# A change to a kernel

A Trainium2 kernel in raw Bass. Each change is traced through the code before it is run; then its result is given, and at the end why.

## The kernel

This version passes the check below. Parts that the changes do not touch are left out, as marked.

~~~python
from contextlib import ExitStack
import numpy as np
import concourse.bass as bass
from concourse import mybir
F32 = mybir.dt.float32
F16 = mybir.dt.float16
BF16 = mybir.dt.bfloat16
I32 = mybir.dt.int32
U32 = mybir.dt.uint32
ALU = mybir.AluOpType
ACT = mybir.ActivationFunctionType
AX = mybir.AxisListType
P = 128
EPS = 1e-5
def at_least(eng, sem, count):
    if isinstance(count, int) and count <= 0:
        return
    eng.wait_ge(sem, count)
def lm_tower(nc, x, table, proj, Wq, bq, Wk, bk, Wv, bv, Wg, bg, We, be, W1, b1, W2, b2, Wp, bp, gamma, beta, out):
    B, S = x.shape
    VOCAB, RANK = table.shape
    D = proj.shape[0]
    G, E = We.shape[0], We.shape[2]
    H = W1.shape[3]
    NT = B * S // P
    TOKENS = NT * P
    CB = S // P
    DR = D - P
    D1 = D + 1
    R1 = RANK + 1
    DL = D + 4 * (1 + G)
    EX = G * E
    K = 2
    HC = H // P
    C = 1 + G
    SLOTS = 4
    ROUNDS = -(-(K * TOKENS // P + EX - 1) // SLOTS)
    ST = ROUNDS * SLOTS
    STP = ST + 2 * SLOTS
    GROUP = 8
    LOAD1, LOAD2 = 48, 16
    DG = D // DR
    BUSY = 9
    LATE = 3
    EARLY = (B - LATE) * CB
    FULL = K * TOKENS // P // SLOTS
    AHEAD = (FULL + 1) * SLOTS - 1
    assert (CB, RANK, K) == (2, 64, 2) and HC * P == H and S == CB * P
    ROW = 2 * D
    HB = HC // 2
    x_rows = nc.dram_tensor("x_rows", [TOKENS, ROW], F32).ap()
    y_rows = nc.dram_tensor("y_rows", [K * TOKENS + SLOTS * P, D], F32).ap()
    with ExitStack() as ctx:
        def sb(name, shape, dt=F32):
            return ctx.enter_context(nc.sbuf_tensor(name, shape, dt))
        def sem(name):
            return ctx.enter_context(nc.semaphore(name))
        diff = sb("diff", [P, P])
        ident = sb("ident", [P, P])
        before = sb("before", [P, P], BF16)
        ones = sb("ones", [P, P], BF16)
        lane = sb("lane", [P, P], F16)
        rank4 = sb("rank4", [P, G])
        step_i = sb("step_i", [P, 3], I32)
        step_f = sb("step_f", [P, 2])
        later = sb("later", [P, SLOTS - 1])
        fill = sb("fill", [P, SLOTS - 1])
        carry = sb("carry", [P, EX, NT])
        row_id = sb("row_id", [P, K, NT])
        dump = sb("dump", [P, ROUNDS, SLOTS])
        ids = sb("ids", [P, NT], I32)
        proj_s = sb("proj_s", [D // 2, 2, 2, RANK])
        projT = sb("projT", [P, D])
        PcT = sb("PcT", [P, CB, D])
        PT = sb("PT", [P, CB, DL])
        Pc = sb("Pc", [D // 2, 2, RANK])
        pmean = sb("pmean", [P, 8])
        mean_w = sb("mean_w", [D // 2, D // 2])
        vkq = sb("vkq", [D // 2, 3, 2, D1])
        vkqT = sb("vkqT", [D // 2, 3, 2, D])
        vkqc = sb("vkqc", [D // 2, 3, 2, R1])
        M1T = sb("M1T", [P, R1])
        M2 = sb("M2", [P, DL])
        gates = sb("gates", [D // 2, 2, C, 4])
        gates_c = sb("gates_c", [D // 2, 2, 4 * C])
        gate_b = sb("gate_b", [P, C, 4])
        Wp_m = sb("Wp_m", [P, D])
        Wp_r = sb("Wp_r", [DR + EX + 1, D])
        b2_s = sb("b2_s", [EX, D])
        b2T_m = sb("b2T_m", [P, EX])
        b2T_r = sb("b2T_r", [DR, EX])
        b2p = sb("b2p", [EX, D])
        gam = sb("gam", [P, D])
        bet = sb("bet", [P, D])
        emb = sb("emb", [P, NT, RANK])
        lowT = sb("lowT", [P, B, P])
        h2 = sb("h2", [P, NT, D])
        lh = sb("lh", [P, 2, CB, R1])
        lT = sb("lT", [P, 2, CB * P])
        gram = sb("gram", [P, 2, R1])
        gv = sb("gv", [P, 2, DL])
        bb = sb("bb", [P, 2, DL])
        x2 = sb("x2", [P, NT, D])
        raw = sb("raw", [P, NT, 4 * C])
        mu2, rs2 = sb("mu2", [P, NT]), sb("rs2", [P, NT])
        stats = sb("stats", [P, 2, CB, 6])
        mv = sb("mv", [P, 3 + LATE, CB, 2])
        ve = sb("ve", [P, 3 + LATE, CB])
        sd = sb("sd", [P, 3 + LATE, CB])
        rs = sb("rs", [P, 3 + LATE, CB])
        tn = sb("tn", [P, 3 + LATE, CB])
        lg = sb("lg", [P, NT * C, 4])
        runs_known, steps_known, pos_step = (sem(n) for n in ("runs_known", "steps_known", "pos_step"))
        rows_done = sem("rows_done")
        hot_own, hot_row = sem("hot_own"), sem("hot_row")
        experts_counted, experts_mm, tokens_known = (sem(n) for n in (
            "experts_counted", "experts_mm", "tokens_known"))
        lx = sb("lx", [P, NT * C, 4])
        r4 = sb("r4", [P, NT * C])
        pr = sb("pr", [P, NT, C, 4])
        pmax = sb("pmax", [P, NT, C])
        first = sb("first", [P, NT, C, 4])
        pr_v, first_v = (a[:, :, :, :].rearrange("p i c e -> p (i c) e") for a in (pr, first))
        pmax_v = pmax[:, :, :].rearrange("p i c -> p (i c)")
        key = sb("key", [P, NT * C, 4])
        kmax = sb("kmax", [P, NT * C])
        pg2 = sb("pg2", [P, NT, G])
        second = sb("second", [P, NT, G])
        gmax2 = sb("gmax2", [P, NT])
        sel = sb("sel", [P, K, NT, EX])
        both = sb("both", [P, NT, EX], BF16)
        wg_ = sb("wg_", [P, NT, G])
        wk = sb("wk", [P, K, NT])
        upto = sb("upto", [P, EX, NT])
        count_i = sb("count_i", [P, 2, EX], I32)
        tiles_e = sb("tiles_e", [P, EX])
        end_e = sb("end_e", [P, EX])
        unit = sb("unit", [P, EX])
        base_e = sb("base_e", [P, EX])
        run_i = sb("run_i", [P, 2, SLOTS - 1], I32)
        run = sb("run", [P, SLOTS - 1])
        run_end = sb("run_end", [P, SLOTS - 1])
        run_step = sb("run_step", [P, SLOTS - 1])
        skipped = sb("skipped", [P, SLOTS - 1])
        tile_of = sb("tile_of", [P, 1])
        beyond = sb("beyond", [P, SLOTS - 1, K * NT])
        moved = sb("moved", [P, K * NT])
        slot_h = sb("slot_h", [P, K * NT], F16)
        step_h = sb("step_h", [P, K * NT], F16)
        rows_h = sb("rows_h", [P, K * NT], F16)
        past = sb("past", [P, EX])
        expert_f = sb("expert_f", [P, 1])
        expert = sb("expert", [1, STP], I32)
        tiles_used = sb("tiles_used", [1, 1], I32)
        steps_loaded = sb("steps_loaded", [1, 1], I32)
        place = sb("place", [P, NT, EX])
        placed = sb("placed", [P, K, NT, EX])
        slot_f = sb("slot_f", [P, K * NT])
        slot_i = sb("slot_i", [P, K * NT], I32)
        slot_t = sb("slot_t", [P, 2, K * NT], I32)
        slot_p = sb("slot_p", [P, 2, K * NT])
        inv = sb("inv", [P, 4, ST])
        token_of = sb("token_of", [P, STP], I32)
        dest_of = sb("dest_of", [P, ST], I32)
        mixw = sb("mixw", [P, NT, D + EX + 1])
        wsel = sb("wsel", [P, NT, EX])
        xg = [sb(f"xg{u}", [P, ROW]) for u in range(SLOTS)]
        xs = [sb(f"xs{u}", [P, DG, P]) for u in range(2)]
        W1_s = [sb(f"W1_s{u}", [P, DG, H // 2]) for u in range(SLOTS)]
        b1_s = [sb(f"b1_s{u}", [P, HC]) for u in range(SLOTS)]
        W2_s = [sb(f"W2_s{u}", [P, HC, D]) for u in range(SLOTS)]
        hT = [sb(f"hT{u}", [P, H]) for u in range(2)]
        yo = [sb(f"yo{u}", [P, D]) for u in range(SLOTS)]
        ys = sb("ys", [P, K, NT, D])
        room = ys[:, 0, :, :].rearrange("p i d -> p (i d)").bitcast(F16)
        hot_lane = room[:, 0:K * NT * P].rearrange("p (m l) -> p m l", l=P)
        hot_tile = room[:, K * NT * P:K * NT * (P + ST)].rearrange("p (m t) -> p m t", t=ST)
        stats_w = sb("stats_w", [P, 2, 8])
        ss3, ve3, sd3_s, rs3, tn3 = (sb(n, [P, NT]) for n in ("ss3", "ve3", "sd3_s", "rs3", "tn3"))
        mixT_m = sb("mixT_m", [P, 2, P])
        mixT_r = sb("mixT_r", [DR + EX + 1, 2, P])
        idle = sb("idle", [P, 8])
        warm = sb("warm", [P, P])
        fin = ys[:, 0, :, :]
        pA = [ctx.enter_context(nc.psum_tensor(f"pA{u}", [P, 1024], F32)) for u in range(2)]
        pX = [ctx.enter_context(nc.psum_tensor(f"pX{u}", [P, 512], F32)) for u in range(2)]
        pY = [ctx.enter_context(nc.psum_tensor(f"pY{u}", [P, 512], F32)) for u in range(2)]
        def units(v, j):
            return pA[v][:, 512 * (j // HB) + j % HB * P:512 * (j // HB) + (j % HB + 1) * P]
        ps_low = pX[1][:, 0:P]
        ps_hc = pA[0][:, 512:512 + CB * D].rearrange("p (c d) -> p c d", c=CB)
        ps_lT = pA[1][0:R1, 0:CB * P]
        ps_g = pX[0][0:R1, 0:R1]
        ps_v = pX[0][0:R1, P:P + DL]
        ps_b = pY[0][0:R1, 0:DL]
        ps_o = pY[1][:, 0:CB * DL].rearrange("p (c d) -> p c d", c=CB)
        ps_pr = pA[1][:, 0:D]
        ps_mean = pA[1][0:D // 2, 512:512 + RANK]
        ps_w = [ps[0:D // 2, 0:2 * D].rearrange("p (b n) -> p b n", b=2) for ps in (pX[0], pY[0], pY[1])]
        ps_m2 = pY[1][0:RANK, 0:D]
        ps_vkqc = pY[0][0:D // 2, 0:6 * RANK].rearrange("p (m a r) -> p m a r", m=3, a=2)
        ps_gmean = pA[1][0:D // 2, 512 + P:512 + P + 4 * C]
        ps_M2g, ps_PTg = pA[1][0:R1, 512 + 2 * P:512 + 2 * P + 4 * C], pA[1][:, 512 + 3 * P:512 + 3 * P + 4 * C]
        ps_m1 = pY[1][0:R1, 0:R1]
        ps_2m, ps_2r = pY[0][:, D:D + EX], pY[0][0:DR, D + EX:D + 2 * EX]
        ps_2p = pY[1][0:EX, 0:D]
        ps_rank = pX[0][:, 0:NT * EX].rearrange("p (i e) -> p i e", e=EX)
        ps_tot = pX[1][:, 0:NT * EX].rearrange("p (e i) -> p e i", e=EX)
        ps_inv = pY[0][:, 0:ST]
        ps_expert_row = pY[1][0:1, 0:P]
        ps_experts = pY[1][0:1, 0:STP]
        def ps_y(i):
            banks = [pY[0], pY[1], pA[0][:, 0:512], pA[0][:, 512:1024], pA[1][:, 0:512], pA[1][:, 512:1024]]
            return banks[i // 2 % 6][:, i % 2 * D:(i % 2 + 1) * D]
        GROUPS = [(0, 4), (4, 8), (8, 12), (12, 14), (14, 16)]
        ROOT_AT = {hi + 4: (g, lo, hi) for g, (lo, hi) in enumerate(GROUPS)}
        ids_in = sem("ids_in")
        gathered = [sem(f"gathered{b}") for b in range(B)]
        proj_in, vkq_in, gate_in, tail_in, b2_in, b2p_in = (sem(n) for n in (
            "proj_in", "vkq_in", "gate_in", "tail_in", "b2_in", "b2p_in"))
        consts, idle_set, warm_set = sem("consts"), sem("idle_set"), sem("warm_set")
        dve_done = sem("dve_done")
        masks = sem("masks")
        zeros, PT_done = sem("zeros"), sem("PT_done")
        projT_mm, projT_ev, mean_mm, PcT_done, Pc_done = (sem(n) for n in (
            "projT_mm", "projT_ev", "mean_mm", "PcT_done", "Pc_done"))
        vkqT_mm, vkqT_ev, M2_mm, M2_ev, kq_mm, kq_ev, M1_mm, M1_ev, kq_bias = (sem(n) for n in (
            "vkqT_mm", "vkqT_ev", "M2_mm", "M2_ev", "kq_mm", "kq_ev", "M1_mm", "M1_ev", "kq_bias"))
        b2T_mm, b2T_ev, b2p_mm, b2p_ev = (sem(n) for n in ("b2T_mm", "b2T_ev", "b2p_mm", "b2p_ev"))
        low_mm, low_ev = sem("low_mm"), sem("low_ev")
        h_mm, h_read, l_done = sem("h_mm"), sem("h_read"), sem("l_done")
        var12, sd12 = sem("var12"), sem("sd12")
        lT_mm, lT_ev = sem("lT_mm"), sem("lT_ev")
        gram_mm, gram_ev = sem("gram_mm"), sem("gram_ev")
        gv_mm, gv_ev = sem("gv_mm"), sem("gv_ev")
        bb_mm, bb_ev = sem("bb_mm"), sem("bb_ev")
        att_mm, h2_ev, x2_done = sem("att_mm"), sem("h2_ev"), sem("x2_done")
        x2_out = sem("x2_out")
        norm2 = sem("norm2")
        gate_b_in, gmean_mm, gates_done, gates_mm = (sem(n) for n in ("gate_b_in", "gmean_mm", "gates_done", "gates_mm"))
        lg_ready, lg_exp = sem("lg_ready"), sem("lg_exp")
        picked, counted = sem("picked"), sem("counted")
        hot, inv_mm, routed, pool_done, slots_known, ends_known, experts_known, proj_twice = (sem(n) for n in (
            "hot", "inv_mm", "routed", "pool_done", "slots_known", "ends_known", "experts_known", "proj_twice"))
        resid = sem("resid")
        pool_passed = sem("pool_passed")
        tok_in = [sem(f"tok_in{u}") for u in range(SLOTS)]
        w1_in = [sem(f"w1_in{u}") for u in range(SLOTS)]
        w2_in = [sem(f"w2_in{u}") for u in range(SLOTS)]
        sent = [sem(f"sent{u}") for u in range(SLOTS)]
        xs_mm, xs_ev, up_mm, gelu_done, down_mm, y_ev = (sem(n) for n in (
            "xs_mm", "xs_ev", "up_mm", "gelu_done", "down_mm", "y_ev"))
        moe_done, y_half, pe_passed = sem("moe_done"), sem("y_half"), sem("pe_passed")
        ys_in = [sem(f"ys_in{b}") for b in range(B)]
        y1w, mix_done, mixT_mm, mixT_ev, proj_mm, fin_done, fin_out = (sem(n) for n in (
            "y1w", "mix_done", "mixT_mm", "mixT_ev", "proj_mm", "fin_done", "fin_out"))
        var3, sd3, squared, z_done, centred = (sem(n) for n in ("var3", "sd3", "squared", "z_done", "centred"))
        W1_e = W1.rearrange("g e d h -> (g e) d h")
        b1_e = b1.rearrange("g e h -> (g e) h")
        W2_e = W2.rearrange("g e (j p) d -> (g e) p j d", p=P)
        x_store = x_rows.rearrange("(p i) d -> p i d", i=NT)
        y_load = y_rows[0:K * TOKENS, :].rearrange("(k p i) d -> k p i d", k=K, i=NT)
        out_b = out.rearrange("b (p c) d -> b p c d", c=CB)
        STEPS = B + 3
        def stage(s, off):
            return 0 <= s - off < B
        def norms(s):
            return slice(0, 2 if stage(s, 3) else 1) if s < B else slice(3, 3 + LATE)
        def tiles_in_use(eng):
            eng.wait_ge(experts_known, 1)
            return eng.value_load(tiles_used[0:1, 0:1], min_val=FULL * SLOTS, max_val=ST)
        block = ctx.enter_context(nc.Block())
        @block.sync
        def _(sp):
            with nc.allow_non_contiguous_dma(reason="small weights and ids"):
                sp.dma_start(ids[:, :].rearrange("p (b c) -> p b c", c=CB),
                             x.rearrange("b (p c) -> p b c", c=CB)).then_inc(ids_in, 16)
                sp.dma_start(proj_s[:, :, 0, :], proj.rearrange("(p a) r -> p a r", a=2)).then_inc(proj_in, 16)
                for n, (w, b) in enumerate(((Wv, bv), (Wk, bk), (Wq, bq))):
                    sp.dma_start(vkq[:, n, :, 0:D], w.rearrange("(p a) d -> p a d", a=2)).then_inc(vkq_in, 16)
                for n, b in enumerate((bv, bk, bq)):
                    sp.dma_start(vkq[:, n, :, D:D1], b.rearrange("(p a o) -> p a o", a=2, o=1)).then_inc(vkq_in, 16)
                sp.wait_ge(zeros, 1)
                sp.dma_start(M2[RANK:R1, 0:D], bv.rearrange("(a d) -> a d", a=1)).then_inc(vkq_in, 16)
                we = We.rearrange("g d e -> d g e")
                sp.dma_start(gates[:, :, 0, :], Wg.rearrange("(p a) e -> p a e", a=2)).then_inc(gate_in, 16)
                for a in range(2):
                    sp.dma_start(gates[:, a, 1:C, :], we.rearrange("(p a) g e -> a p g e", a=2)[a]).then_inc(gate_in, 16)
                sp.dma_start(gate_b[:, 0, :], bg.partition_broadcast(P)).then_inc(gate_b_in, 16)
                sp.dma_start(gate_b[:, 1:C, :], be.partition_broadcast(P)).then_inc(gate_b_in, 16)
                sp.dma_start(b2_s[:, :], b2.rearrange("g e d -> (g e) d")).then_inc(b2_in, 16)
                sp.dma_start(Wp_m[:, :], Wp[0:P, :]).then_inc(b2_in, 16)
                sp.dma_start(Wp_r[0:DR, :], Wp[P:D, :]).then_inc(b2_in, 16)
                sp.dma_start(Wp_r[DR + EX:DR + EX + 1, :], bp.rearrange("(a d) -> a d", a=1)).then_inc(tail_in, 16)
                sp.dma_start(gam[:, :], gamma.partition_broadcast(P)).then_inc(tail_in, 16)
                sp.dma_start(bet[:, :], beta.partition_broadcast(P)).then_inc(tail_in, 16)
            for b in range(B):
                sp.wait_ge(x2_done, b + 1)
                rows = slice(CB * b, CB * b + CB)
                for twin in range(2):
                    sp.dma_start(x_store[:, rows, :].rearrange("p i (g n f) -> p i g n f", g=DG, n=2)[:, :, :, twin, :],
                                 x2[:, rows, :].rearrange("p i (g f) -> p i g f", g=DG)).then_inc(x2_out, 16)
            sp.wait_ge(b2p_ev, 1)
            sp.dma_start(Wp_r[DR:DR + EX, :], b2p[:, :]).then_inc(b2p_in, 16)
            sp.wait_ge(experts_known, 1)
            sp.wait_ge(runs_known, 1)
            def load(t, u):
                e = sp.value_load(expert[0:1, bass.ds(t, 1)], min_val=0, max_val=EX - 1)
                for n in range(2):
                    sp.dma_start(W1_s[u][n * DR:(n + 1) * DR, :, :], W1_e[bass.ds(e, 1), :, n * H // 2:(n + 1) * H // 2].rearrange(
                        "a (g f) h -> (a f) g h", g=DG)).then_inc(w1_in[u], 16)
                with nc.allow_non_contiguous_dma(reason="one expert's bias in columns"):
                    sp.dma_start(b1_s[u][:, :], b1_e[bass.ds(e, 1), :].rearrange("a (j p) -> p (a j)", p=P)).then_inc(w1_in[u], 16)
                sp.dma_start(W2_s[u][:, :, :], W2_e[bass.ds(e, 1)].rearrange("a p j d -> (a p) j d")).then_inc(w2_in[u], 16)
            for t in range(SLOTS):
                if t == SLOTS - 2:
                    sp.wait_ge(pool_passed, 2)
                load(t, t)
            def renew(t, v):
                new = sp.value_load(expert[0:1, bass.ds(t, 1)], min_val=0, max_val=EX - 1)
                old = sp.value_load(expert[0:1, bass.ds(t - SLOTS, 1)], min_val=0, max_val=EX - 1)
                with sp.If(new != old):
                    load(t, v)
                with sp.Else():
                    sp.sem_inc(w1_in[v], LOAD1)
                    sp.sem_inc(w2_in[v], LOAD2)
            def body(t, u):
                sp.wait_ge(down_mm, t)
                renew(t + SLOTS - 1, (u + SLOTS - 1) % SLOTS)
            for u in range(1, SLOTS):
                body(u, u)
            with sp.Fori(1, FULL) as i:
                for u in range(SLOTS):
                    body(i * SLOTS + u, u)
            used = tiles_in_use(sp)
            with sp.Fori(FULL, ROUNDS) as i:
                for u in range(SLOTS):
                    v = (u + SLOTS - 1) % SLOTS
                    with sp.If(used > i * SLOTS + u + SLOTS - 1):
                        sp.wait_ge(down_mm, i * SLOTS + u)
                        renew(i * SLOTS + u + SLOTS - 1, v)
            loaded = sp.value_load(steps_loaded[0:1, 0:1], min_val=AHEAD, max_val=ST)
            for u in range(SLOTS):
                sp.wait_ge(w1_in[u], (loaded + (SLOTS - 1 - u)) // SLOTS * LOAD1)
            for u in range(SLOTS):
                sp.wait_ge(sent[u], (used + (SLOTS - 1 - u)) // SLOTS * 16)
            sp.sem_inc(moe_done, 1)
            for b in range(B):
                sp.dma_start(ys[:, :, CB * b:CB * b + CB, :].rearrange("p k i d -> p k (i d)"),
                             y_load[:, :, CB * b:CB * b + CB, :].rearrange("k p i d -> p k (i d)")).then_inc(ys_in[b], 16)
            for b in range(B):
                sp.wait_ge(fin_done, b + 1)
                sp.dma_start(out_b[b], fin[:, CB * b:CB * b + CB, :]).then_inc(fin_out, 16)
            sp.wait_ge(fin_out, 16 * B)
        @block.gpsimd
        def _(pool):
            iota = dict(allow_small_or_imprecise_dtypes=True)
            pool.iota(diff[:, :], [[1, P]], base=0, channel_multiplier=-1, **iota).then_inc(consts, 1)
            pool.iota(step_i[:, 0:1], [[0, 1]], base=0, channel_multiplier=1).then_inc(consts, 1)
            pool.wait_ge(ids_in, 16)
            for i in range(NT):
                pool.indirect_dma_start(emb[:, i, :], None, table, bass.IndirectOffsetOnAxis(
                    ap=ids[:, i:i + 1].bitcast(U32), axis=0)).then_inc(gathered[i // CB], 16)
            pool.iota(lane[:, :], [[1, P]], base=0, channel_multiplier=0, **iota).then_inc(consts, 1)
            pool.iota(rank4[:, :], [[-1, G]], base=G, channel_multiplier=0, **iota).then_inc(consts, 1)
            pool.iota(fill[:, :], [[-1, SLOTS - 1]], base=SLOTS - 1, channel_multiplier=0, **iota).then_inc(consts, 1)
            pool.iota(row_id[:, 0, :], [[1, NT]], base=1, channel_multiplier=NT, **iota).then_inc(consts, 1)
            pool.iota(row_id[:, 1, :], [[-1, NT]], base=-1, channel_multiplier=-NT, **iota).then_inc(consts, 1)
            pool.iota(dump[:, :, :], [[0, ROUNDS], [P, SLOTS]], base=K * TOKENS, channel_multiplier=1, **iota).then_inc(consts, 1)
            pool.memset(token_of[:, ST:STP], 0).then_inc(consts, 1)
            for i in range(NT):
                if i % CB == 0:
                    pool.wait_ge(norm2, i // CB + 1)
                ins = pool.tensor_scalar(x2[:, i, 0:D], h2[:, i, :], mu2[:, i:i + 1], rs2[:, i:i + 1], ALU.subtract, ALU.mult)
                if i % CB == CB - 1:
                    ins.then_inc(x2_done, 1)
            pool.wait_ge(ends_known, 1)
            pool.wait_ge(masks, 3)
            pool.wait_ge(runs_known, 1)
            steps = [0]
            def linked(ins):
                steps[0] += 1
                ins.then_inc(pool_done, 1)
                pool.wait_ge(pool_done, steps[0])
            linked(pool.tensor_tensor(skipped[:, :], later[:, :], run[:, :], ALU.mult))
            into = step_f[:, 0:1]
            for k in range(SLOTS - 1):
                linked(pool.tensor_tensor(tile_of[:, :], into, skipped[:, k:k + 1], ALU.add))
                into = tile_of[:, :]
            linked(pool.tensor_tensor(past[:, :], tile_of[:, :].to_broadcast([P, EX]), end_e[:, :], ALU.subtract))
            linked(pool.tensor_scalar(past[:, :], past[:, :], 0.0, None, ALU.is_ge))
            width = EX // 2
            while width:
                into = past[:, 0:width] if width > 1 else expert_f[:, :]
                linked(pool.tensor_tensor(into, past[:, 0:width], past[:, width:2 * width], ALU.add))
                width //= 2
            pool.tensor_scalar(expert_f[:, :], expert_f[:, :], float(EX - 1), None, ALU.min).then_inc(experts_counted, 1)
            pool.tensor_copy(rows_h[:, :], row_id[:, :, :].rearrange("p k i -> p (k i)")).then_inc(rows_done, 1)
            pool.wait_ge(rows_done, 1)
            for q in range(K * NT // GROUP):
                ms = slice(q * GROUP, (q + 1) * GROUP)
                pool.wait_ge(hot_own, q + 1)
                pool.tensor_tensor(hot_tile[:, ms, :], hot_tile[:, ms, :],
                                   rows_h[:, ms].unsqueeze(2).to_broadcast([P, GROUP, ST]), ALU.mult).then_inc(hot_row, 1)
            pool.wait_ge(tokens_known, 1)
            pool.wait_ge(x2_out, 32 * B)
            def gather(t):
                u = t % SLOTS
                at_least(pool, xs_mm, t - SLOTS + 1)
                pool.indirect_dma_start(xg[u][:, :], None, x_rows, bass.IndirectOffsetOnAxis(
                    ap=token_of[:, t:t + 1].bitcast(U32), axis=0)).then_inc(tok_in[u], 16)
            def scatter(t):
                u = t % SLOTS
                pool.wait_ge(y_ev, t + 1)
                pool.indirect_dma_start(y_rows, bass.IndirectOffsetOnAxis(
                    ap=dest_of[:, t:t + 1].bitcast(U32), axis=0), yo[u][:, :], None).then_inc(sent[u], 16)
            for t in range(SLOTS):
                gather(t)
                pool.sem_inc(pool_passed, 1)
            pool.wait_ge(tail_in, 48)
            pool.wait_ge(x2_done, B)
            pool.tensor_tensor(h2[:, :, :], h2[:, :, :], bet[:, :].unsqueeze(1).to_broadcast([P, NT, D]),
                               ALU.add).then_inc(resid, 1)
            pool.wait_ge(routed, 1)
            used = tiles_in_use(pool)
            loaded = pool.value_load(steps_loaded[0:1, 0:1], min_val=AHEAD, max_val=ST)
            gather(SLOTS)
            gather(SLOTS + 1)
            for t in range(ST):
                ahead = t + SLOTS + 2
                if ahead < FULL * SLOTS + 2:
                    gather(ahead)
                elif ahead < ST + 2:
                    with pool.If(used > ahead - 2):
                        gather(ahead)
                if t < FULL * SLOTS:
                    scatter(t)
                else:
                    with pool.If(used > t):
                        scatter(t)
            for u in range(SLOTS):
                pool.wait_ge(w2_in[u], (loaded + (SLOTS - 1 - u)) // SLOTS * LOAD2)
                pool.wait_ge(tok_in[u], (used + (SLOTS + 1 - u)) // SLOTS * 16)
        @block.scalar
        def _(act):
            def copy(dst, src, s=None):
                ins = nc.scalar.activation(dst, src, ACT.Copy)
                if s is not None:
                    ins.then_inc(s, 1)
            loads = [0]
            def load_table(function):
                loads[0] += 1
                nc.scalar.activation(idle[:, loads[0]:loads[0] + 1], idle[:, 0:1], function)
            def exponentials(lo, hi):
                act.wait_ge(lg_ready, 1 if lo == 0 else 2)
                nc.scalar.activation(lg[:, C * lo:C * hi, :], lx[:, C * lo:C * hi, :], ACT.Exp).then_inc(lg_exp, 1)
            act.wait_ge(projT_mm, 1)
            act.wait_ge(zeros, 1)
            copy(projT[:, :].rearrange("q (p a) -> q a p", a=2), ps_pr.rearrange("q (a p) -> q a p", a=2), projT_ev)
            act.wait_ge(projT_ev, 1)
            for c in range(CB):
                rows = slice(c * RANK, (c + 1) * RANK)
                copy(PT[rows, c, 0:D], projT[rows, :], PT_done)
            act.wait_ge(idle_set, 1)
            load_table(ACT.Sqrt)
            def low_turned(b):
                act.wait_ge(low_mm, b + 1)
                copy(lowT[:, b, :], ps_low, low_ev)
            def roots(s, count):
                act.wait_ge(var12, count)
                nc.scalar.activation(sd[:, norms(s), :], ve[:, norms(s), :], ACT.Sqrt).then_inc(sd12, 1)
            low_turned(0)
            for s in range(STEPS):
                if s == 0:
                    for m in range(3):
                        act.wait_ge(vkqT_mm, m + 1)
                        copy(vkqT[:, m, :, :], ps_w[m], vkqT_ev)
                if stage(s, 2):
                    b = s - 2
                    act.wait_ge(gram_mm, b + 1)
                    at_least(act, gv_mm, b - 1)
                    copy(gram[0:R1, b % 2, :], ps_g, gram_ev)
                    act.wait_ge(lT_mm, b + 1)
                    at_least(act, att_mm, b - 1)
                    copy(lT[0:R1, b % 2, :], ps_lT, lT_ev)
                if stage(s, 0) and s > 0:
                    low_turned(s)
                if s == B + 1:
                    exponentials(0, EARLY)
                if stage(s, 3):
                    b = s - 3
                    act.wait_ge(att_mm, b + 1)
                    copy(h2[:, CB * b:CB * b + CB, :], ps_o[:, :, 0:D])
                    copy(raw[:, CB * b:CB * b + CB, :], ps_o[:, :, D:DL], h2_ev)
                if stage(s, 2):
                    b = s - 2
                    act.wait_ge(gv_mm, b + 1)
                    at_least(act, bb_mm, b - 1)
                    copy(gv[0:R1, b % 2, :], ps_v, gv_ev)
                    act.wait_ge(bb_mm, b + 1)
                    at_least(act, att_mm, b - 1)
                    copy(bb[0:R1, b % 2, :], ps_b, bb_ev)
                if s < B:
                    roots(s, s + 1)
                if s == 1:
                    act.wait_ge(M2_mm, 1)
                    copy(M2[0:RANK, 0:D].rearrange("q (p a) -> q a p", a=2), ps_m2.rearrange("q (a p) -> q a p", a=2), M2_ev)
                    act.wait_ge(kq_mm, 1)
                    copy(vkqc[:, :, :, 0:RANK], ps_vkqc, kq_ev)
                    act.wait_ge(M1_mm, 1)
                    nc.scalar.activation(M1T[0:R1, :], ps_m1, ACT.Copy, scale=float(D) ** -0.5).then_inc(M1_ev, 1)
                    act.wait_ge(gates_mm, 1)
                    copy(M2[0:R1, D:DL], ps_M2g, M2_ev)
                    for c in range(CB):
                        rows = slice(c * RANK, (c + 1) * RANK)
                        copy(PT[rows, c, D:DL], ps_PTg[rows, :], PT_done)
                if s == B:
                    load_table(ACT.Exp)
                if s == B + 1:
                    load_table(ACT.Sqrt)
            roots(B + 2, B + 1)
            load_table(ACT.Exp)
            act.wait_ge(b2T_mm, 1)
            copy(b2T_m[:, :], ps_2m)
            copy(b2T_r[:, :], ps_2r, b2T_ev)
            exponentials(EARLY, NT)
            load_table(ACT.Gelu)
            act.wait_ge(b2p_mm, 1)
            copy(b2p[:, :], ps_2p, b2p_ev)
            act.wait_ge(experts_mm, 1)
            copy(expert[:, :], ps_experts)
            copy(tiles_used[:, :], end_e[0:1, EX - 1:EX], experts_known)
            def body(t, u, loads):
                v = u % 2
                act.wait_ge(up_mm, t + 1)
                at_least(act, down_mm, t - 1)
                act.wait_ge(w1_in[u], loads)
                for j in range(HC):
                    ins = nc.scalar.activation(hT[v][:, j * P:(j + 1) * P], units(v, j), ACT.Gelu, bias=b1_s[u][:, j:j + 1])
                ins.then_inc(gelu_done, 1)
            for u in range(SLOTS):
                body(u, u, LOAD1)
# ... lines 543 to 551 left out
            def scaled(i):
                act.wait_ge(ys_in[i // CB], 16)
                nc.scalar.activation(ys[:, 0, i, :], ys[:, 0, i, :], ACT.Copy, scale=wk[:, 0, i:i + 1]).then_inc(y1w, 1)
            def turned_mix(j):
                act.wait_ge(mixT_mm, j + 1)
                at_least(act, proj_mm, j - 1)
                copy(mixT_m[:, j % 2, :], pX[j % 2][:, 0:P])
                copy(mixT_r[:, j % 2, :], pX[j % 2][0:DR + EX + 1, P:2 * P], mixT_ev)
            def square(i):
                act.wait_ge(proj_mm, i // 2 * 2 + 2)
                nc.scalar.activation(ys[:, 1, i, :], ps_y(i), ACT.Square, accum_out=ss3[:, i:i + 1]).then_inc(squared, 1)
# ... lines 563 to 574 left out
        def _(dve):
            made = [0]
            def link(ins):
                made[0] += 1
                ins.then_inc(dve_done, 1)
                dve.wait_ge(dve_done, made[0])
# ... lines 581 to 616 left out
            def root_input(n, ready):
                nc.vector.tensor_scalar(ve[:, n, :], mv[:, n, :, 1], EPS, 0.25, ALU.add, ALU.mult).then_inc(ready, 1)
            def newton(n):
                link(nc.vector.tensor_tensor(tn[:, n, :], rs[:, n, :], ve[:, n, :], ALU.mult))
                return nc.vector.tensor_tensor(tn[:, n, :], tn[:, n, :], sd[:, n, :], ALU.add)
            def inverse_root(n, root, count):
                dve.wait_ge(root, count)
                link(nc.vector.reciprocal(rs[:, n, :], sd[:, n, :]))
                link(newton(n))
                link(nc.vector.reciprocal(rs[:, n, :], tn[:, n, :]))
            V = nc.vector
            def exponents(lo, hi, n):
                rows = slice(C * lo, C * hi)
                N = C * (hi - lo)
                lg_v = lg[:, rows, :].rearrange("p (i c) e -> p i (c e)", c=C)
                link(V.tensor_tensor(lg_v, raw[:, lo:hi, :], rs2[:, lo:hi].unsqueeze(2).to_broadcast([P, hi - lo, 4 * C]), ALU.mult))
                link(V.tensor_tensor(lg_v, lg_v, gate_b[:, :, :].rearrange("p c e -> p (c e)").unsqueeze(1).to_broadcast(
                    [P, hi - lo, 4 * C]), ALU.add))
                link(V.tensor_reduce(r4[:, rows], lg[:, rows, :], AX.X, ALU.max))
                V.tensor_tensor(lx[:, rows, :], lg[:, rows, :], r4[:, rows].unsqueeze(2).to_broadcast([P, N, 4]),
                                ALU.subtract).then_inc(lg_ready, 1)
            def probabilities(lo, hi, n):
                rows = slice(C * lo, C * hi)
                N = C * (hi - lo)
                dve.wait_ge(lg_exp, n)
                link(V.tensor_reduce(r4[:, rows], lg[:, rows, :], AX.X, ALU.add))
                link(V.reciprocal(r4[:, rows], r4[:, rows]))
                link(V.tensor_tensor(pr_v[:, rows, :], lg[:, rows, :], r4[:, rows].unsqueeze(2).to_broadcast([P, N, 4]),
                                     ALU.mult))
            def top(chosen, best, prob, n, keys, kbest):
                link(V.tensor_reduce(best, prob, AX.X, ALU.max))
                link(V.tensor_tensor(chosen, prob, best.unsqueeze(2).to_broadcast([P, n, 4]), ALU.is_equal))
                link(V.tensor_tensor(keys, chosen, rank4[:, :].unsqueeze(1).to_broadcast([P, n, 4]), ALU.mult))
                link(V.tensor_reduce(kbest, keys, AX.X, ALU.max))
                return V.tensor_tensor(chosen, keys, kbest.unsqueeze(2).to_broadcast([P, n, 4]), ALU.is_equal)
            def pick(lo, hi):
                rows, tiles, n = slice(C * lo, C * hi), slice(lo, hi), hi - lo
                link(top(first_v[:, rows, :], pmax_v[:, rows], pr_v[:, rows, :], C * n, key[:, rows, :], kmax[:, rows]))
                link(V.scalar_tensor_tensor(out=pg2[:, tiles, :], in0=first[:, tiles, 0, :], scalar=-4.0,
                                            in1=pr[:, tiles, 0, :], op0=ALU.mult, op1=ALU.add))
                link(top(second[:, tiles, :], gmax2[:, tiles], pg2[:, tiles, :], n, key[:, 0:n, :], kmax[:, 0:n]))
                for k, group in enumerate((first[:, tiles, 0, :], second[:, tiles, :])):
                    ins = V.tensor_tensor(sel[:, k, tiles, :].rearrange("p i (g e) -> p i g e", g=G),
                                          group.unsqueeze(3).to_broadcast([P, n, G, E]), first[:, tiles, 1:C, :], ALU.mult)
                link(ins)
                return V.tensor_tensor(both[:, tiles, :], sel[:, 0, tiles, :], sel[:, 1, tiles, :], ALU.add)
            for s in range(STEPS):
# ... lines 664 to 699 left out
                if stage(s, 3):
                    tiles = slice(CB * (s - 3), CB * (s - 2))
                    V.tensor_copy(mu2[:, tiles], mv[:, 1, :, 0])
                    link(V.tensor_copy(rs2[:, tiles], rs[:, 1, :]))
                    dve.sem_inc(norm2, 1)
                if s == 0:
                    dve.wait_ge(gmean_mm, 1)
# ... lines 707 to 712 left out
            link(V.tensor_copy(rs2[:, EARLY:NT].rearrange("p (b c) -> p b c", c=CB), rs[:, ns, :]))
            dve.sem_inc(norm2, LATE)
            exponents(EARLY, NT, 2)
            probabilities(EARLY, NT, 2)
# ... lines 717 to 745 left out
            def one_hots(hots, numbers, lo, hi):
                shape = [P, hi - lo, hots.shape[2]]
                return V.tensor_tensor(hots[:, lo:hi, :], lane[:, 0:shape[2]].unsqueeze(1).to_broadcast(shape),
                                       numbers[:, lo:hi].unsqueeze(2).to_broadcast(shape), ALU.is_equal)
            def hot_lanes(lo, hi):
                one_hots(hot_lane, slot_h, lo, hi).then_inc(hot, hi - lo)
# ... lines 752 to 791 left out
            def turned(t, v):
                dve.wait_ge(xs_mm, t + 1)
                at_least(dve, up_mm, t - 1)
                for n in range(2):
                    ins = V.tensor_copy(xs[v][:, :, n * DR:(n + 1) * DR], pX[n][:, 0:D].rearrange("p (g t) -> p g t", g=DG))
                ins.then_inc(xs_ev, 1)
            turned(0, 0)
            turned(1, 1)
            def body(t, u, i):
                v = u % 2
                turned(t + 2, v)
                dve.wait_ge(down_mm, t + 1)
                at_least(dve, sent[u], 16 * i)
                V.tensor_copy(yo[u][:, :], pY[0][:, 0:D]).then_inc(y_half, 1)
                dve.wait_ge(y_half, t + 1)
                V.tensor_tensor(yo[u][:, :], pY[1][:, 0:D], yo[u][:, :], ALU.add).then_inc(y_ev, 1)
# ... lines 808 to 829 left out
            def mix(i):
                dve.wait_ge(y1w, i + 1)
                V.scalar_tensor_tensor(out=mixw[:, i, 0:D], in0=ys[:, 1, i, :], scalar=wk[:, 1, i:i + 1],
                                       in1=ys[:, 0, i, :], op0=ALU.mult, op1=ALU.add).then_inc(mix_done, 1)
            def scaled_down(i):
                dve.wait_ge(proj_mm, i + 1)
                V.scalar_tensor_tensor(out=fin[:, i, :], in0=ps_y(i), scalar=rs3[:, i:i + 1], in1=gam[:, :],
                                       op0=ALU.mult, op1=ALU.mult).then_inc(z_done, 1)
                if i % CB == CB - 1:
                    tiles = slice(i + 1 - CB, i + 1)
                    dve.wait_ge(z_done, i + 1)
                    V.tensor_tensor(fin[:, tiles, :], fin[:, tiles, :], h2[:, tiles, :], ALU.add).then_inc(fin_done, 1)
# ... lines 842 to 862 left out
        def _(pe):
            def two(out_ap, m_l, m_r, r_l, r_r):
                pe.matmul(out_ap, m_l, r_l, start=True, stop=False)
                return pe.matmul(out_ap, m_r, r_r, start=False, stop=True)
            def fill_idle(count, tile):
                for _ in range(count):
                    pe.matmul(pX[0][:, 0:P], tile, tile, start=True, stop=True)
# ... lines 870 to 896 left out
            def halves(out_ap, lhsT, rhs):
                for c in range(2):
                    mm = pe.matmul(out_ap, lhsT(c), rhs(c), start=(c == 0), stop=(c == 1))
                return mm
# ... lines 901 to 916 left out
            def low_turn(b):
                pe.wait_ge(gathered[b], 16 * CB)
                at_least(pe, low_ev, b)
                pe.transpose(ps_low, emb[:, CB * b:CB * b + CB, :].rearrange("p c r -> p (c r)"),
                             ident[:, :]).then_inc(low_mm, 1)
# ... lines 922 to 993 left out
            def keep_busy(scratch):
                for _ in range(BUSY):
                    pe.matmul(scratch, ident[:, :], ident[:, :], start=True, stop=True)
            keep_busy(pA[1][:, 0:P])
            half_rows = [slice(n * DR, (n + 1) * DR) for n in range(2)]
            def turn(t, u, loads):
                pe.wait_ge(tok_in[u], loads)
                at_least(pe, xs_ev, t)
                pe.sem_inc(pe_passed, 1)
                for g in range(DG):
                    for n, rows in enumerate(half_rows):
                        mm = pe.transpose(pX[n][:, g * DR:(g + 1) * DR], xg[u][rows, g * P:(g + 1) * P], ident[rows, rows])
                mm.then_inc(xs_mm, 1)
            def up(t, u, loads):
                v = u % 2
                pe.wait_ge(xs_ev, t + 1)
                pe.wait_ge(w1_in[u], loads)
                at_least(pe, gelu_done, t - 1)
                pe.sem_inc(pe_passed, 1)
                for g in range(DG):
                    for j in range(HB):
                        for n, rows in enumerate(half_rows):
                            mm = pe.matmul(units(v, n * HB + j), W1_s[u][rows, g, j * P:(j + 1) * P], xs[v][rows, g, :],
                                           start=(g == 0 and j == 0), stop=(g == DG - 1), skip_group_check=True)
                mm.then_inc(up_mm, 1)
            def down(t, u, loads):
                v = u % 2
                pe.wait_ge(w2_in[u], loads)
                pe.wait_ge(gelu_done, t + 1)
                at_least(pe, y_ev, t)
                pe.sem_inc(pe_passed, 1)
                for j in range(HC):
                    for n, rows in enumerate(half_rows):
                        mm = pe.matmul(pY[n][:, 0:D], hT[v][rows, j * P:(j + 1) * P], W2_s[u][rows, j, :],
                                       start=(j == 0), stop=(j == HC - 1))
                mm.then_inc(down_mm, 1)
            turn(0, 0, 16)
            up(0, 0, LOAD1)
            turn(1, 1, 16)
            def next_up(t, u, i):
                up(t + 1, (u + 1) % SLOTS, LOAD1 * (i + (2 if u == SLOTS - 1 else 1)))
            def next_turn(t, u, i):
                turn(t + 2, (u + 2) % SLOTS, 16 * (i + (2 if u >= SLOTS - 2 else 1)))
            def body(t, u, i):
                next_turn(t, u, i)
                next_up(t, u, i)
                down(t, u, LOAD2 * (i + 1))
# ... lines 1041 to 1068 left out
_INS = ["x", "L0_tok_embed_table", "L0_tok_proj_up", "L0_attn_Wq", "L0_attn_bq", "L0_attn_Wk", "L0_attn_bk", "L0_attn_Wv",
        "L0_attn_bv", "L0_ffn_Wg", "L0_ffn_bg", "L0_ffn_We", "L0_ffn_be", "L0_ffn_W1", "L0_ffn_b1", "L0_ffn_W2",
        "L0_ffn_b2", "L0_ffn_Wp", "L0_ffn_bp", "L0_ffn_gamma", "L0_ffn_beta"]
def kernel(**inputs):
# ... lines 1073 to 1076 left out
    for name in _INS:
        a = np.ascontiguousarray(inputs[name])
        arrays[f"in_{name}_dram"] = a
        args.append(nc.dram_tensor(f"in_{name}_dram", a.shape, mybir.dt.from_np(a.dtype), kind="ExternalInput").ap())
    shape = (*inputs["x"].shape, inputs["L0_tok_proj_up"].shape[0])
    out = nc.dram_tensor("out_0_dram", shape, F32, kind="ExternalOutput").ap()
# ... lines 1083 to 1086 left out
~~~

## The check

Each version is built for the chip and then run in the instruction-level simulator with its race detector on. The run must end, and the outputs must be finite and agree with the reference within bounds. A version can fail by a data race, a semaphore race, a deadlock, NaN or inf, wrong values, a read of memory that it has not written, or a refusal by the build. The simulator fills memory that was never written with NaN and refuses most reads of bytes that still belong to an earlier tile.

## Change 1, to the kernel above

~~~diff
--- before.py
+++ after.py
@@ -304,29 +304,33 @@
             sp.dma_start(Wp_r[DR:DR + EX, :], b2p[:, :]).then_inc(b2p_in, 16)
             sp.wait_ge(experts_known, 1)
             sp.wait_ge(runs_known, 1)
-            def load(t, u):
-                e = sp.value_load(expert[0:1, bass.ds(t, 1)], min_val=0, max_val=EX - 1)
+            def load_w1(e, u):
                 for n in range(2):
                     sp.dma_start(W1_s[u][n * DR:(n + 1) * DR, :, :], W1_e[bass.ds(e, 1), :, n * H // 2:(n + 1) * H // 2].rearrange(
                         "a (g f) h -> (a f) g h", g=DG)).then_inc(w1_in[u], 16)
                 with nc.allow_non_contiguous_dma(reason="one expert's bias in columns"):
                     sp.dma_start(b1_s[u][:, :], b1_e[bass.ds(e, 1), :].rearrange("a (j p) -> p (a j)", p=P)).then_inc(w1_in[u], 16)
+            def load_w2(e, u):
                 sp.dma_start(W2_s[u][:, :, :], W2_e[bass.ds(e, 1)].rearrange("a p j d -> (a p) j d")).then_inc(w2_in[u], 16)
             for t in range(SLOTS):
                 if t == SLOTS - 2:
                     sp.wait_ge(pool_passed, 2)
-                load(t, t)
-            def renew(t, v):
+                e = sp.value_load(expert[0:1, bass.ds(t, 1)], min_val=0, max_val=EX - 1)
+                load_w1(e, t)
+                load_w2(e, t)
+            def renew(t, v, free):
                 new = sp.value_load(expert[0:1, bass.ds(t, 1)], min_val=0, max_val=EX - 1)
                 old = sp.value_load(expert[0:1, bass.ds(t - SLOTS, 1)], min_val=0, max_val=EX - 1)
                 with sp.If(new != old):
-                    load(t, v)
+                    sp.wait_ge(gelu_done, free)
+                    load_w1(new, v)
+                    sp.wait_ge(down_mm, free)
+                    load_w2(new, v)
                 with sp.Else():
                     sp.sem_inc(w1_in[v], LOAD1)
                     sp.sem_inc(w2_in[v], LOAD2)
             def body(t, u):
-                sp.wait_ge(down_mm, t)
-                renew(t + SLOTS - 1, (u + SLOTS - 1) % SLOTS)
+                renew(t + SLOTS - 1, (u + SLOTS - 1) % SLOTS, t)
             for u in range(1, SLOTS):
                 body(u, u)
             with sp.Fori(1, FULL) as i:
@@ -337,8 +341,7 @@
                 for u in range(SLOTS):
                     v = (u + SLOTS - 1) % SLOTS
                     with sp.If(used > i * SLOTS + u + SLOTS - 1):
-                        sp.wait_ge(down_mm, i * SLOTS + u)
-                        renew(i * SLOTS + u + SLOTS - 1, v)
+                        renew(i * SLOTS + u + SLOTS - 1, v, i * SLOTS + u)
             loaded = sp.value_load(steps_loaded[0:1, 0:1], min_val=AHEAD, max_val=ST)
             for u in range(SLOTS):
                 sp.wait_ge(w1_in[u], (loaded + (SLOTS - 1 - u)) // SLOTS * LOAD1)
~~~

### Trace

1. The diff, hunk by hunk.
- `load(t, u)` becomes `load_w1(e, u)` (two `W1_s` DMAs and one `b1_s` DMA, 48 on `w1_in[u]`) and `load_w2(e, u)` (one DMA, 16 on `w2_in[u]`). The expert number comes in as an argument.
- The prologue loop reads `expert[t]` itself and calls both for t = 0..3. `wait_ge(pool_passed, 2)` stays before t = 2.
- `renew(t, v, free)` gains `wait_ge(gelu_done, free)` before `load_w1` and `wait_ge(down_mm, free)` before `load_w2`, both inside `If(new != old)`. The Else arm keeps its two `sem_inc` lines.
- `body(t, u)` loses `sp.wait_ge(down_mm, t)` and passes `t` as `free`.
- The conditional tail loop loses `sp.wait_ge(down_mm, i * SLOTS + u)` and passes that value as `free`.
- No buffer, shape or PSUM bank is new.

2. Sizes. `GROUPS` ends at 16, consistent with NT = 16. B = 8 then follows from CB = 2, and TOKENS = 2048. `gate_b` columns of 4 with EX = G * E suggest G = E = 4 and EX = 16. Then K * TOKENS // P = 32, FULL = 8, ROUNDS = ceil(47 / 4) = 12, ST = 48. SBUF does not grow.

3. Loading arm, W1 and b1. Question: is slot v free of readers when `gelu_done >= free` passes? For `body(1, 1)`, renew(4, 0, 1) overwrites slot 0, last used by tile 0. `gelu_done >= 1` comes from the last activation of ACT's body 0, which reads `b1_s[0]`. That body waited `up_mm >= 1`, carried by the last matmul of `up(0)`, which reads `W1_s[0]`. The Trainium skill states that MATMULs complete in program order and that ScalarE is strict FIFO. A middle trip, i = 4, u = 2: step 21 goes into slot 1, free = 18, and the last user is tile 17, whose gelu is the 18th. The reads are closed by that line.

4. Loading arm, W2. `wait_ge(down_mm, free)` with free = 1 means `down(0)` is complete, the last reader of `W2_s[0]`. It precedes `load_w2`. For i = 4, u = 2 it needs 18, which is tile 17. Closed by the same wait as before, now placed later.

5. Question: can the earlier gelu wait deadlock? SP waits for gelu of tile t-1, which needs `up(t-1)`, whose weights were issued in the prologue or at least three renewals before. `down_mm >= t` needs `down(t-1)` and, in PE order, `next_turn` and `next_up` for t+1 and t. Tile t's load was issued in the prologue or as renew of an earlier body. SP needs nothing from its own later lines. No cycle appears.

6. Operands. `new` is a loaded register value used inside the arm for `bass.ds(new, 1)`, with bounds 0..EX-1. `expert` is not rewritten after `experts_known`, so it equals the value the old second load would have read. In the Fori, `free` is `i * SLOTS + u`, the kind of expression already given to `wait_ge(down_mm, ...)`. Legal on SP.

7. Else arm. The removed wait used to stand in front of both arms. Now, when `new == old`, SP executes `sem_inc(w1_in[v], LOAD1)` and `sem_inc(w2_in[v], LOAD2)` with no wait. Question: does another line order them after the previous load of that slot?
- Prologue: SP issues the DMAs for slots 0..3. After t = 3 nothing waits for their completion.
- `body(1, 1)`: renew(4, 0, 1). If `expert[4] == expert[0]`, SP adds 48 to `w1_in[0]` and 16 to `w2_in[0]` at once.
- PE's `up(0, 0, LOAD1)` waits `w1_in[0] >= 48`, and ACT's body 0 waits for the same 48. The three DMAs can meet it, or the `sem_inc` alone can, with the DMAs still in flight.
- `pool_passed >= 2` orders SP only after Pool has issued gathers 0 and 1. It says nothing about the weight DMAs.

8. Is the equal case reached? There are at least 32 tiles over 16 experts, and `run`, `later` and `skipped` shift steps so that a slot walks a stretch of consecutive tiles. The first steps of slot 0 are neighbouring tiles of the sorted order, and an average expert owns about 256 rows, two or more tiles. The computation of `run` is partly left out, but the Else arm exists for that case. Equal neighbours should occur in most slots.

9. Slot 3 by hand. `load_w1` for step 3 is the last prologue load. Bodies 1 and 2 may each take Else and add nothing to the delay. `body(3, 3)` handles step 6 in slot 2. Then Fori i = 1, u = 0 handles step 7 in slot 3. If `expert[7] == expert[3]`, `w1_in[3]` gets 48 directly behind the three DMA issues. The Trainium skill says that a DMA's count means landed data only at the full increment, and that two DMAs in flight sharing a semaphore let the later one fill the count of the earlier one. That is this state, with SP's `sem_inc` in the place of the later DMA: `up(3)` waits for 48.

10. Later trips. After an If arm, SP issues `load_w1` and `load_w2`, then up to three further renewals in other slots. If those and the slot's next renewal are all Else, its increment follows without any `down_mm` wait. The wait on `LOAD1 * (k+1)` can again be met by a foreign increment. The last trips in the `used` loop have the same form. Final waits on `loaded` compare totals, which remain right, so the run ends.

11. What a detector meets. The increments from DMA queues and SP's `sem_inc` on `w1_in[u]` are unordered with the PE and ACT waits for the earlier threshold. That holds on every schedule once an Else arm follows an unconsumed load. An actual read of half-landed `W1_s` depends on timing: slots 0 and 1 are loaded well before tokens are gathered, so their data may have landed. Stale or unwritten reads follow only when the wait passes early.

12. Weighing. The loading arm is sound by `gelu_done` and `down_mm`. The Else arm lost its only order against consumers, so one wait on `w1_in` or `w2_in` can be met by different increments. This fault is structural and comes in the first rounds; the data race on `W1_s` or `W2_s` is its consequence and ranks second. The forecast is a semaphore race.

Verdict before the run: it fails with a semaphore race (chance of passing: 5 in 100).

### Result

The version failed with a semaphore race.

~~~text
SemaphoreRace: SP (I-241) increments semaphore 191:w1_in0 from 48 to 96 and is not ordered after PE (I-3323)'s wait for it >= 48, which can be met by SP (I-114) (incremented it to 16), SP (I-119) (incremented it to 32), SP (I-124) (incremented it to 48) and also by this update: on hardware the wait may pass after either.
~~~

## Trying a fix

Step 7: SP I-241 is the Else increment of `w1_in0` to 96; PE I-3323 waits for 48, reached through SP I-114, I-119 and I-124. The Else increment of `w1_in` lacks order after the slot waits by PE and ACT, that of `w2_in` after PE's. One `down_mm` wait in `renew` covers both counts and every caller.

~~~diff
--- before.py
+++ after.py
@@ -328,4 +328,5 @@
                     load_w2(new, v)
                 with sp.Else():
+                    sp.wait_ge(down_mm, free)
                     sp.sem_inc(w1_in[v], LOAD1)
                     sp.sem_inc(w2_in[v], LOAD2)
~~~

`down(free - 1)` follows PE's `up` wait on `w1_in` and its own wait on `w2_in`, and its `gelu_done` wait brings in ACT's wait, so both Else increments come after every wait for the old counts. The loading arm keeps its early W1 load. The added wait is the one that stood before both arms, so a deadlock is unlikely. The remaining risk is a race in the `gelu_done` path that the first fault hid. Chance of passing: 90 in 100.

The patched version passed the check.

The pass confirms that `sp.wait_ge(down_mm, free)` at the head of the Else arm removes the race; the patched version was not run on a chip. It cures the fault and leaves the loading arm's early W1 load alone. It gives up a little in the Else arm: for `w1_in[v]`, a `gelu_done` wait would order the increment already.

## Why change 1 failed

For a wait for at least a count, an increment that it did not count is safe when ordered after the wait, or after the increments that the wait counted. The race message states that the first order is missing; the second is missing too, since the prologue issues its DMAs without waiting for them to land. Before the change, `sp.wait_ge(down_mm, t)` stood before both arms; the change left a `down_mm` wait in the loading arm alone.

A chip can be harmed too. The Trainium skill's DMA page says a wait can pass early when a later DMA's increments fill the count of a DMA in flight, and a bare `sem_inc` can fill it in the same way. PE or ACT could then read `W1_s` or `b1_s` before it lands. No run shown has corrupted output.

The trace in hindsight. Step 7 decided it: the same `sem_inc`, the same `up(0, 0, LOAD1)` wait and the same slot as the message. Step 9 is false in two places. "`load_w1` for step 3 is the last prologue load": `load_w2(e, 3)` comes after it. "directly behind the three DMA issues": `load_w2(e, 3)` and the renewals of steps 4, 5 and 6 stand between. Step 2 inferred B, G and E from the shapes, and step 8 guessed that equal neighbours occur, with `run` partly left out. The message settles that the Else increment on `w1_in0` occurs. The `w2_in` increment, which step 7 also names, follows the `down_mm` wait in the patched version. The data race from an early pass was not shown by any run.

To carry over. When a wait moves into one arm of a conditional, check whether the other arm's bare `sem_inc` on a semaphore shared with DMAs still comes after the consumers' earlier waits on that semaphore, or after the increments that those waits counted.
